# A change to a kernel

A Trainium2 kernel in raw Bass. Each change is traced through the code before it is run; then its result is given, and at the end why.

## The inputs

From the reference program:

~~~python
kernel_name = 'mk_vit_tower_d1_tok_img1024_r4_cdf952'
~~~

The reference program's inputs, by name, type and shape:

~~~text
x: float32 [16, 3, 256, 256]
L0_tok_scharr: float32 [2, 1, 3, 3]
L0_attn_W_dq: float32 [256, 64]
L0_attn_W_uq: float32 [64, 256]
L0_attn_W_dkv: float32 [256, 64]
L0_attn_W_uk: float32 [64, 256]
L0_attn_W_uv: float32 [64, 256]
L0_attn_W_o: float32 [256, 256]
L0_ffn_weight: float32 [256, 256]
~~~

## The kernel

This version passes the check below. Parts that the changes do not touch are left out, as marked.

~~~python
import concourse.bass as bass
from concourse import mybir
from contextlib import ExitStack
F32 = mybir.dt.float32
BF16 = mybir.dt.bfloat16
ALU = mybir.AluOpType
ACT = mybir.ActivationFunctionType
AX = mybir.AxisListType
P = 128
IMAGES = 16
CH = 3
S = 256
D = 256
T = S // P
DC = 64
H = 16
DK = D // H
GRAY = (0.2989, 0.587, 0.114)
EPS = 1e-5
TAPS = 3
FILTERS = 2
RB = 32
NB = S // RB
RI = RB + TAPS - 1
KC = TAPS * RI
FOOT = TAPS * RB
ROW_LOADS = TAPS + RI - RB
W2 = D + 2
PARTS = 3
SLOTS = 2 * PARTS
SLOTS_OF_PART = (slice(0, 5, 4), slice(1, 6, 4), slice(2, 4))
PRODUCTS = 6
FROM_Q = ((0, 0), (1, 0), (0, 2))
FROM_K = ((4, 1), (4, 1), (3, 1))
OPERAND_LOADS = len(FROM_Q) + len(FROM_K)
KQ = PRODUCTS * DK
BL = 32
STEPS = S // BL - 1
KB = KQ + STEPS
KM = KB + PARTS
G = 4
NG = H // G
HALF = H // T
VW = 32
NQ = S // VW
MASK = -3.0e38
SCALE = DK ** -0.5
FIRST = -4
LAST = IMAGES + 2
H_RING = 5
V_RING = 4
ST_RING = 3
ON_VECTOR = 2
def live(n):
    return 0 <= n < IMAGES
def upto(n):
    return min(max(n + 1, 0), IMAGES)
def head_of(g, i):
    return (g // 2) * HALF + g % 2 + 2 * i
def need(engine, semaphore, count):
    if count > 0:
        engine.wait_ge(semaphore, count)
def build(nc, x, scharr, w_dq, w_uq, w_dkv, w_uk, w_uv, w_o, w_ffn, out):
    gray_dram = nc.dram_tensor("gray_padded", [IMAGES, S + 2, W2], F32, kind="Internal").ap()
    parts_dram = nc.dram_tensor("qk_parts", [IMAGES, SLOTS, T, P, S], BF16, kind="Internal").ap()
    with ExitStack() as ctx:
        def sb(name, shape, dt=F32):
            return ctx.enter_context(nc.sbuf_tensor(name, shape, dt))
        def sem(name):
            return ctx.enter_context(nc.semaphore(name))
# ... lines 71 to 91 left out
        signs = sb("signs", [P, T, D])
# ... lines 93 to 130 left out
        bank = ctx.enter_context(nc.psum_tensor("bank", [P, 8, 512], F32))
# ... lines 132 to 145 left out
        ps_w = bank[:, 7, :].rearrange("p (c o) -> p c o", c=T)
# ... lines 147 to 154 left out
        out_in = sem("out_in")
# ... lines 156 to 163 left out
        signed = sem("signed")
        turned = sem("turned")
# ... lines 166 to 171 left out
        parts_out = [sem(f"parts_out{i}") for i in range(2)]
        third_out = [sem(f"third_out{i}") for i in range(2)]
# ... lines 174 to 180 left out
        abs_done = sem("abs_done")
# ... lines 182 to 190 left out
        xt_copied = sem("xt_copied")
        c_done = sem("c_done")
        c_copied = sem("c_copied")
        qk_done = sem("qk_done")
        v_done = sem("v_done")
        v_copied = sem("v_copied")
        part0_done = sem("part0_done")
        rest_done = sem("rest_done")
# ... lines 199 to 202 left out
        max_hi_done = sem("max_hi_done")
# ... lines 204 to 208 left out
        k1_done = sem("k1_done")
# ... lines 210 to 212 left out
        o_turned = sem("o_turned")
# ... lines 214 to 217 left out
        y_done = sem("y_done")
# ... lines 219 to 226 left out
        yt_copied = sem("yt_copied")
        ffn_done = sem("ffn_done")
        z_done = sem("z_done")
        block = ctx.enter_context(nc.Block())
        @block.sync
        def _(sp):
            def load_x(n):
                need(sp, gray_done, upto(n - 2))
                sp.dma_start(x_sb[:, n % 2, :, :, :],
                             x[n:n + 1].rearrange("a c (t p) w -> p (a c) t w", p=P)
                             ).then_inc(x_in[n % 2], 16)
# ... lines 238 to 258 left out
            def store_slots(n, slots, done):
                sp.dma_start(parts_dram[n:n + 1, slots].rearrange("a c t p s -> p (a c t) s"),
                             parts[:, n % 2, slots, :, :].rearrange("p c t s -> p (c t) s")).then_inc(done, 16)
            def store_parts(n):
                sp.wait_ge(part1_done, n + 1)
                for slots in (slice(0, 2), slice(4, 6)):
                    store_slots(n, slots, parts_out[n % 2])
            def store_third(n):
                sp.wait_ge(part2_done, n + 1)
                store_slots(n, SLOTS_OF_PART[2], third_out[n % 2])
            def load_operands(n, groups):
                slot = T * P * S
                for hf in range(T):
                    for j in groups:
                        for st, (first, stride) in ((q_st, FROM_Q[j]), (k_st, FROM_K[j])):
                            sp.dma_start(st[j * 2 * DK:(j + 1) * 2 * DK, n % ST_RING, hf, :, :],
                                         bass.AP(parts_dram.tensor, (n * SLOTS + first) * slot + hf * P * S,
                                                 [[HALF * S, DK], [stride * slot, 2], [1, HALF * S]])
                                         ).then_inc(st_in[n % ST_RING], 16)
            def load_early(n):
                sp.wait_ge(parts_out[n % 2], 2 * 16 * (n // 2 + 1))
                need(sp, k1_done, NG * (n - ST_RING + 1))
                load_operands(n, (0, 1))
            def load_late(n):
                sp.wait_ge(third_out[n % 2], 16 * (n // 2 + 1))
                load_operands(n, (2,))
            def store_z(n):
                need(sp, z_done, n + 1)
                sp.dma_start(out[n:n + 1].rearrange("a (t p) d -> p (a t) d", p=P),
                             z[:, n % 2, :, :]).then_inc(z_out[n % 2], 16)
            def load_taps():
                sp.dma_start(taps_row[:, :, :, :].rearrange("p f y x -> p (f y x)"),
# ... lines 291 to 297 left out
            def load_projections():
                sp.dma_start(w_c[:, :, 0:DC], w_dq.rearrange("(t p) c -> p t c", p=P)).then_inc(weights_in, 16)
                sp.dma_start(w_c[:, :, DC:2 * DC], w_dkv.rearrange("(t p) c -> p t c", p=P)
                             ).then_inc(weights_in, 16)
                sp.dma_start(raw_qk[0:DC, :], w_uq).then_inc(up_in, 16)
                sp.dma_start(raw_qk[DC:2 * DC, :], w_uk).then_inc(up_in, 16)
                sp.dma_start(w_v[DC:2 * DC, :], w_uv).then_inc(weights_in, 16)
            def load_outputs():
                sp.dma_start(raw_w[:, :, :], w_ffn.rearrange("(t p) i -> p t i", p=P)).then_inc(ffn_in, 16)
                sp.dma_start(w_out[:, :, :], w_o.rearrange("(t p) n -> p t n", p=P)).then_inc(out_in, 16)
            load_x(0)
            load_taps()
# ... lines 310 to 314 left out
            sp.dma_start(q_st[KQ:KB, :, :, :, :].rearrange("p n t h s -> p (n t h) s"),
                         steps_q[:, :].unsqueeze(1).to_broadcast([STEPS, ST_RING * H, S])).then_inc(steps_in, 16)
            sp.dma_start(k_st[KQ:KM, :, :, :, :].rearrange("p n t h s -> p (n t h) s"),
                         steps_k[:, :].unsqueeze(1).to_broadcast([STEPS + PARTS, ST_RING * H, S])
                         ).then_inc(steps_in, 16)
            for i in range(FIRST, LAST + 1):
                if live(i + 1):
                    store_parts(i + 1)
                    load_early(i + 1)
                    store_third(i + 1)
                    load_late(i + 1)
                if live(i - 3):
                    store_z(i - 3)
                if live(i + 5) and i > FIRST:
                    load_x(i + 5)
                if live(i + 4):
                    store_gray(i + 4)
                    load_rows(i + 4)
                if i == -4:
                    load_projections()
                if i == -3:
                    load_outputs()
            for s in range(2):
                sp.wait_ge(z_out[s], 16 * IMAGES // 2)
        @block.gpsimd
        def _(pool):
            def draw_diagonals():
                for dx in range(TAPS):
                    if dx:
# ... lines 344 to 377 left out
            def sum_edges(n):
                pool.wait_ge(abs_done, T * (n + 1))
                need(pool, y_done, upto(n - H_RING))
                need(pool, xn_done, T * upto(n - H_RING))
                pool.tensor_tensor(h_ring[:, n % H_RING, :, :], edge[:, :, 0, :], edge[:, :, 1, :],
                                   ALU.add).then_inc(h_done, 1)
            def scale_x(n):
                pool.wait_ge(mv_done, T * (n + 1))
                need(pool, xn_done, T * n)
                pool.tensor_scalar(var[:, :], mv[:, :, 1], EPS, None, ALU.add).then_inc(var_done, 1)
                pool.tensor_scalar(less[:, :], mv[:, :, 0], -1.0, None, ALU.mult).then_inc(less_done, 1)
                pool.wait_ge(var_done, n + 1)
                pool.tensor_tensor(rstd[:, :], var[:, :], power[:, :], ALU.pow).then_inc(rstd_done, 1)
                pool.wait_ge(rstd_done, n + 1)
                pool.wait_ge(less_done, n + 1)
                pool.tensor_tensor(shift[:, :], less[:, :], rstd[:, :], ALU.mult).then_inc(shift_done, 1)
            def scale_y(n):
                pool.wait_ge(mv2_done, T * (n + 1))
                need(pool, yn_done, T * n)
                pool.tensor_scalar(var2[:, :], mv2[:, :, 1], EPS, None, ALU.add).then_inc(var2_done, 1)
                pool.tensor_scalar(less2[:, :], mv2[:, :, 0], -1.0, None, ALU.mult).then_inc(less2_done, 1)
                pool.wait_ge(var2_done, n + 1)
                pool.tensor_tensor(rstd2[:, :], var2[:, :], power[:, :], ALU.pow).then_inc(rstd2_done, 1)
                pool.wait_ge(rstd2_done, n + 1)
                pool.wait_ge(less2_done, n + 1)
                pool.tensor_tensor(shift2[:, :], less2[:, :], rstd2[:, :], ALU.mult).then_inc(shift2_done, 1)
            def third_part(n):
                pool.wait_ge(part1_done, n + 1)
                pool.tensor_tensor(parts[:, n % 2, SLOTS_OF_PART[2], :, :], rest[:, :, :, :],
                                   parts[:, n % 2, SLOTS_OF_PART[1], :, :],
                                   ALU.subtract).then_inc(part2_done, 1)
# ... lines 409 to 423 left out
            def normalize(n, c):
                k = T * n + c + 1
                pool.wait_ge(recip_done, k)
                need(pool, at_done, k - T)
                pool.tensor_tensor(attn[:, c, :, :, :].rearrange("p q x d -> p x q d"), u[:, c, :, :, 0:DK],
                                   recip[:, c, :, :].unsqueeze(3).to_broadcast([P, 2, NQ, DK]),
                                   ALU.mult).then_inc(attn_done, 1)
# ... lines 431 to 445 left out
            pool.memset(v_ring[:, :, :, :, DK:VW], 1.0).then_inc(ones_set, 1)
            pool.wait_ge(drawn, 2 * TAPS + 4)
            pool.wait_ge(ones_set, 1)
            for i in range(FIRST, LAST + 1):
                if live(i - 1):
                    cut_max(i - 1, 1)
                if live(i + 2):
                    sum_edges(i + 2)
                    scale_x(i + 2)
                if live(i - 2):
                    normalize(i - 2, 1)
                if live(i + 1) and i + 1 >= ON_VECTOR:
                    third_part(i + 1)
                if live(i):
                    cut_max(i, 0)
                if live(i - 1):
                    normalize(i - 1, 0)
                if live(i - 2):
                    scale_y(i - 2)
        @block.scalar
        def _(act):
            def first_gray(n):
                act.wait_ge(x_in[n % 2], 16 * (n // 2 + 1))
                need(act, gray_out[n % 2], 16 * (n // 2))
                nc.scalar.activation(gray[:, n % 2, :, 1:D + 1], x_sb[:, n % 2, 0, :, :],
                                     ACT.Copy, scale=GRAY[0]).then_inc(red_done, 1)
            def both_edges(n):
                need(act, h_done, n)
                for t in range(T):
                    act.wait_ge(filters_done, T * n + t + 1)
                    nc.scalar.activation(edge[:, t, :, :], ps_edge[:, t, :, :], ACT.Abs).then_inc(abs_done, 1)
            def normalize_x(n):
                act.wait_ge(shift_done, n + 1)
                need(act, xt_done, n)
                for t in range(T):
                    nc.scalar.activation(xn[:, t, :], h_ring[:, n % H_RING, t, :], ACT.Identity,
                                         bias=shift[:, t:t + 1], scale=rstd[:, t:t + 1]).then_inc(xn_done, 1)
            def copy_xt(n):
                act.wait_ge(xt_done, n + 1)
                need(act, c_done, n)
                nc.scalar.copy(xn_t[:, :, :], ps_xt).then_inc(xt_copied, 1)
            def copy_c(n):
                act.wait_ge(c_done, n + 1)
                need(act, v_done, n)
                nc.scalar.copy(c_t[:, :], ps_c).then_inc(c_copied, 1)
            def first_part(n):
                need(act, parts_out[n % 2], 2 * 16 * (n // 2))
                need(act, third_out[n % 2], 16 * (n // 2))
                act.wait_ge(qk_done, n + 1)
                for i in (1, 0):
                    nc.scalar.copy(parts[:, n % 2, 4 * i, :, :], ps_qk[i]).then_inc(part0_done, 1)
            def second_part(n):
                act.wait_ge(rest_done, 2 * (n + 1))
                nc.scalar.copy(parts[:, n % 2, SLOTS_OF_PART[1], :, :], rest[:, :, :, :]).then_inc(part1_done, 1)
            def copy_v(n):
                act.wait_ge(v_done, n + 1)
                act.wait_ge(ones_set, 1)
                need(act, o_done, NG * upto(n - V_RING))
                nc.scalar.copy(v_ring[:, n % V_RING, :, :, 0:DK],
                               ps_v.rearrange("p t (h d) -> p t h d", d=DK)).then_inc(v_copied, 1)
            def copy_max_rows(n, hf):
                act.wait_ge(mt_done, 2 * n + hf + 1)
                need(act, row_in[0], 16 * (n + hf))
                need(act, row_in[1], 16 * n)
                nc.scalar.copy(top_rows[:, :], ps_mt[0:PARTS * HALF, 0:S]).then_inc(mt_copied, 1)
                act.wait_ge(mt_copied, 2 * n + hf + 1)
                act.dma_start(q_st[KB:KM, n % ST_RING, hf, :, :], top_rows[:, :]).then_inc(row_in[hf], 16)
            def exp_first(n, g):
                at = NG * n + g
                act.wait_ge(k0_done, at + 1)
                need(act, o_done, at - NG + 1)
                nc.scalar.activation(probs[:, g, :, 0:S].rearrange("p h (b s) -> p b h s", b=T), ps_k0, ACT.Exp, scale=SCALE).then_inc(exp0_done, 1)
            def exp_second(n, g):
                at = NG * n + g
                act.wait_ge(k1_done, at + 1)
                nc.scalar.activation(probs[:, g, :, S:S + P], ps_k1, ACT.Exp, scale=SCALE).then_inc(exp1_done, 1)
            def normalize_y(n):
                act.wait_ge(shift2_done, n + 1)
                need(act, yt_done, n)
                for t in range(T):
                    nc.scalar.activation(yn[:, t, :], y[:, n % 2, t, :], ACT.Identity,
                                         bias=shift2[:, t:t + 1], scale=rstd2[:, t:t + 1]).then_inc(yn_done, 1)
            def copy_yt(n):
                act.wait_ge(yt_done, n + 1)
                need(act, ffn_done, n)
                nc.scalar.copy(yn_t[:, :, :], ps_yt).then_inc(yt_copied, 1)
            act.wait_ge(warmed, 1)
            nc.scalar.activation(first[:, :], first[:, :], ACT.Copy)
            act.wait_ge(bordered, 1)
            for i in range(FIRST, LAST + 1):
                if live(i - 1):
                    exp_first(i - 1, 0)
                    exp_second(i - 1, 0)
                if live(i + 1):
                    second_part(i + 1)
                    copy_v(i + 1)
                if live(i - 1):
                    copy_max_rows(i - 1, 1)
                if live(i - 3):
                    copy_yt(i - 3)
                if live(i + 2):
                    normalize_x(i + 2)
                if live(i - 1):
                    exp_first(i - 1, 1)
                    exp_second(i - 1, 1)
                if live(i + 4):
                    first_gray(i + 4)
                if live(i + 2):
                    copy_xt(i + 2)
                if live(i - 1):
                    exp_first(i - 1, 2)
                    exp_second(i - 1, 2)
                if live(i):
                    copy_max_rows(i, 0)
                if live(i + 2):
                    copy_c(i + 2)
                if live(i - 1):
                    exp_first(i - 1, 3)
                    exp_second(i - 1, 3)
                if live(i + 2) and i < 0:
                    first_part(i + 2)
                if live(i + 3):
                    both_edges(i + 3)
                if live(i + 2) and i >= 0:
                    first_part(i + 2)
                if live(i - 2):
                    normalize_y(i - 2)
        @block.vector
        def _(dve):
            def make_band():
                dve.wait_ge(taps_in, (1 + RI - RB) * 16)
                for dx in range(TAPS):
                    shift_rows = slice(dx * RB, (dx + 1) * RB)
# ... lines 579 to 595 left out
            def make_up():
                dve.wait_ge(up_in, 2 * 16)
                nc.vector.tensor_copy(w_qk[:, :, :, :],
                                      raw_qk[:, :].rearrange("p (t h d) -> p t d h", t=T, d=DK)
                                      ).then_inc(up_ready, 1)
            def make_signs():
                dve.wait_ge(ffn_in, 16)
                nc.vector.tensor_scalar(above[:, :, :], raw_w[:, :, :], 0.0, None, ALU.is_gt).then_inc(compared, 1)
                dve.wait_ge(compared, 1)
                nc.vector.scalar_tensor_tensor(signs[:, :, :], raw_w[:, :, :], 0.0, above[:, :, :],
                                               ALU.is_lt, ALU.subtract).then_inc(signed, 1)
            def copy_signs():
                dve.wait_ge(turned, 1)
                nc.vector.tensor_scalar(w_sign[:, :, :], ps_w, -1.0, None, ALU.mult).then_inc(sign_ready, 1)
            def rest_of_gray(n):
                g = gray[:, n % 2, :, 1:D + 1]
                dve.wait_ge(red_done, n + 1)
                nc.vector.scalar_tensor_tensor(g, x_sb[:, n % 2, 1, :, :], GRAY[1], g,
                                               ALU.mult, ALU.add).then_inc(green_done, 1)
                dve.wait_ge(green_done, n + 1)
                nc.vector.scalar_tensor_tensor(g, x_sb[:, n % 2, 2, :, :], GRAY[2], g,
                                               ALU.mult, ALU.add).then_inc(gray_done, 1)
            def measure_h(n):
                dve.wait_ge(h_done, n + 1)
                for t in range(T):
                    nc.vector.bn_stats(stats[:, t, :], h_ring[:, n % H_RING, t, :]).then_inc(stats_done, 1)
                need(dve, shift_done, n)
                for t in range(T):
                    dve.wait_ge(stats_done, T * n + t + 1)
                    nc.vector.bn_aggr(mv[:, t, :], stats[:, t, :]).then_inc(mv_done, 1)
            def rest_of_parts(n):
                need(dve, part2_done, n)
                for k, i in enumerate((1, 0)):
                    dve.wait_ge(part0_done, 2 * n + k + 1)
                    nc.vector.tensor_tensor(rest[:, i, :, :], ps_qk[i], parts[:, n % 2, 4 * i, :, :],
                                            ALU.subtract).then_inc(rest_done, 1)
            def third_part(n):
                dve.wait_ge(part1_done, n + 1)
                nc.vector.tensor_tensor(parts[:, n % 2, SLOTS_OF_PART[2], :, :], rest[:, :, :, :],
                                        parts[:, n % 2, SLOTS_OF_PART[1], :, :],
                                        ALU.subtract).then_inc(part2_done, 1)
            def max_hi(n, g):
                if g % 2 == 0:
                    need(dve, cut[1], 2 * n - 1 + g // 2)
                dve.wait_ge(hi_done, NG * n + g + 1)
                nc.vector.tensor_reduce(top[:, 1, g // 2, :, g % 2], ps_hi.rearrange("p b h s -> p h b s"), AX.XY, ALU.max,
                                        negate=True).then_inc(max_hi_done, 1)
            def max_lo(n, g):
                dve.wait_ge(lo_done, NG * n + g + 1)
                nc.vector.tensor_reduce(top[:, 0, g // 2, :, g % 2], ps_lo, AX.X, ALU.max,
                                        negate=True).then_inc(max_lo_done, 1)
            def turn_values(n, g):
                c, x = g // 2, g % 2
                dve.wait_ge(o_done, NG * n + g + 1)
                need(dve, attn_done, T * (n - 1) + c + 1)
                nc.vector.transpose(u[:, c, x, :, :].rearrange("p q d -> p (q d)"), ps_o).then_inc(o_turned, 1)
            def invert(n, c):
                dve.wait_ge(o_turned, NG * n + 2 * c + 2)
                nc.vector.reciprocal(recip[:, c, :, :], u[:, c, :, :, DK]).then_inc(recip_done, 1)
            def turn_attn(n, c):
                dve.wait_ge(attn_done, T * n + c + 1)
                need(dve, proj_done, n - 1)
                nc.vector.transpose(a_t[:, n % 2, c, :],
                                    attn[:, c, :, :, :].rearrange("p q x d -> p (q x d)")).then_inc(at_done, 1)
            def add_y(n):
                dve.wait_ge(proj_done, n + 1)
                need(dve, yn_done, T * (n - 1))
                nc.vector.tensor_tensor(y[:, n % 2, :, :], ps_y, h_ring[:, n % H_RING, :, :],
                                        ALU.add).then_inc(y_done, 1)
                dve.wait_ge(y_done, n + 1)
                for t in range(T):
                    nc.vector.bn_stats(stats2[:, t, :], y[:, n % 2, t, :]).then_inc(stats2_done, 1)
                need(dve, shift2_done, n)
                for t in range(T):
                    dve.wait_ge(stats2_done, T * n + t + 1)
                    nc.vector.bn_aggr(mv2[:, t, :], stats2[:, t, :]).then_inc(mv2_done, 1)
            def add_z(n):
                dve.wait_ge(ffn_done, n + 1)
                need(dve, z_out[n % 2], 16 * (n // 2))
                nc.vector.tensor_tensor(z[:, n % 2, :, :], ps_z, y[:, n % 2, :, :], ALU.add).then_inc(z_done, 1)
            nc.vector.memset(first[:, :], 0.0).then_inc(warmed, 1)
            for i in range(FIRST, LAST + 1):
                if live(i + 1):
                    rest_of_parts(i + 1)
                    if i + 1 < ON_VECTOR:
                        third_part(i + 1)
                if live(i + 2) and i < 2:
                    measure_h(i + 2)
                if live(i):
                    max_hi(i, 0)
                if live(i - 2):
                    turn_values(i - 2, 3)
                    invert(i - 2, 1)
                if live(i + 2) and i >= 2:
                    measure_h(i + 2)
                if live(i):
                    max_lo(i, 0)
                if i == -2:
                    make_up()
                if i == -1:
                    make_signs()
                if live(i):
                    max_hi(i, 1)
                if live(i - 1):
                    turn_values(i - 1, 0)
                if live(i):
                    max_lo(i, 1)
                if live(i - 2):
                    turn_attn(i - 2, 1)
                if i == 0:
                    copy_signs()
                if live(i + 4):
                    rest_of_gray(i + 4)
                if i == -4:
                    make_band()
                if live(i - 3):
                    add_z(i - 3)
                if live(i):
                    max_hi(i, 2)
                if live(i - 1):
                    turn_values(i - 1, 1)
                    invert(i - 1, 0)
                if live(i):
                    max_lo(i, 2)
                if live(i - 2):
                    add_y(i - 2)
                if live(i):
                    max_hi(i, 3)
                if live(i - 1):
                    turn_values(i - 1, 2)
                    turn_attn(i - 1, 0)
                if live(i):
                    max_lo(i, 3)
        @block.tensor
        def _(pe):
            two = G // 2
            def turn(dst, src, done):
                for c in range(T):
                    for t in range(T):
                        last = nc.tensor.transpose(dst[:, c, t * P:(t + 1) * P],
                                                   src[:, t, c * P:(c + 1) * P], ident[:, :])
                last.then_inc(done, 1)
            def product(dst, src_t, w, done):
                for t in range(T):
                    for c in range(T):
                        last = nc.tensor.matmul(dst[:, t, :], src_t[:, c, t * P:(t + 1) * P], w[:, c, :],
                                                start=(c == 0), stop=(c == T - 1))
                last.then_inc(done, 1)
            def filters(n):
                pe.wait_ge(rows_in[n % 2], ROW_LOADS * 16 * (n // 2 + 1))
                need(pe, max_hi_done, NG * upto(n - 3))
                need(pe, abs_done, T * n)
                for t in range(T):
                    for f in range(FILTERS):
                        for b in range(P // RB):
                            last = nc.tensor.matmul(ps_edge[b * RB:(b + 1) * RB, t, f, :], band[0:KC, f, :],
                                                    rows[0:KC, n % 2, t * (P // RB) + b, :],
                                                    start=True, stop=True)
                    last.then_inc(filters_done, 1)
            def turn_x(n):
                pe.wait_ge(xn_done, T * (n + 1))
                need(pe, o_turned, NG * upto(n - 4) + (1 if live(n - 3) else 0))
                need(pe, rest_done, 2 * n)
                turn(ps_xt, xn, xt_done)
            def compress(n):
                pe.wait_ge(xt_copied, n + 1)
                need(pe, o_turned, NG * upto(n - 4) + (2 if live(n - 3) else 0))
                for c in range(T):
                    last = nc.tensor.matmul(ps_c, w_c[:, c, :], xn_t[:, c, :], start=(c == 0), stop=(c == T - 1))
                last.then_inc(c_done, 1)
            def expand_qk(n):
                pe.wait_ge(c_copied, n + 1)
                need(pe, o_turned, NG * upto(n - 4) + (3 if live(n - 3) else 0))
                need(pe, v_copied, upto(n - 1))
                need(pe, y_done, upto(n - 4))
                for t in range(T):
                    for i, low in ((0, 0), (1, DC)):
                        last = nc.tensor.matmul(ps_qk[i][:, t, :],
                                                w_qk[low:low + DC, t, :, :].rearrange("p d h -> p (d h)"),
                                                c_t[low:low + DC, :], start=True, stop=True)
                last.then_inc(qk_done, 1)
            def expand_v(n):
                pe.wait_ge(c_copied, n + 1)
                pe.wait_ge(rest_done, 2 * (n + 1))
                for t in range(T):
                    last = nc.tensor.matmul(ps_v[:, t, :], c_t[DC:2 * DC, t * P:(t + 1) * P], w_v[DC:2 * DC, :],
                                            start=True, stop=True)
                last.then_inc(v_done, 1)
# ... lines 784 to 789 left out
            def hi_scores(n, g):
                q = q_st[0:KB, n % ST_RING, g // 2, :, :]
                k = k_st[0:KB, n % ST_RING, g // 2, :, :]
                if g == 0:
                    pe.wait_ge(st_in[n % ST_RING], T * OPERAND_LOADS * 16 * (n // ST_RING + 1))
                need(pe, max_hi_done, NG * n + g)
                if g == 0:
                    need(pe, abs_done, T * upto(n + 2))
                for i in range(G):
                    hh = g % 2 + 2 * i
                    for b in range(T):
                        nc.tensor.matmul(ps_hi[:, b, i, :], q[:, hh, P:S], k[:, hh, b * P:(b + 1) * P],
                                         start=(i == 0), stop=(i == G - 1 and b == 0), skip_group_check=True)
                mask_blocks(ps_hi[:, 1, :, :], mask_qk, hi_done)
            def lo_scores(n, g):
                q = q_st[0:KB, n % ST_RING, g // 2, :, :]
                k = k_st[0:KB, n % ST_RING, g // 2, :, :]
                need(pe, max_lo_done, NG * n + g)
                for i in range(G):
                    hh = g % 2 + 2 * i
                    nc.tensor.matmul(ps_lo[:, i, :], q[:, hh, 0:P], k[:, hh, 0:P],
                                     start=(i == 0), stop=False, skip_group_check=True)
                mask_blocks(ps_lo, mask_qk, lo_done)
            def key_scores_first(n, g):
                q = q_st[0:KM, n % ST_RING, g // 2, :, :]
                k = k_st[0:KM, n % ST_RING, g // 2, :, :]
                if g % 2 == 0:
                    pe.wait_ge(row_in[g // 2], 16 * (n + 1))
                need(pe, exp0_done, NG * n + g)
                for i in range(G):
                    hh = g % 2 + 2 * i
                    for b in range(T):
                        nc.tensor.matmul(ps_k0[:, b, i, :], k[:, hh, 0:P], q[:, hh, b * P:(b + 1) * P],
                                         start=(i == 0), stop=(i == G - 1 and b == 1), skip_group_check=True)
                mask_blocks(ps_k0[:, 0, :, :], mask_kq, k0_done)
# ... lines 825 to 837 left out
            def values(n, g):
                at = NG * n + g
                if g == 0:
                    pe.wait_ge(v_copied, n + 1)
                pe.wait_ge(exp1_done, at + 1)
                need(pe, o_turned, at)
                if g == 0:
                    need(pe, yt_copied, upto(n - 2))
                if g == 1:
                    need(pe, xt_copied, upto(n + 3))
                if g == 2:
                    need(pe, c_copied, upto(n + 3))
                if g == 3:
                    need(pe, rest_done, 2 * upto(n + 3))
                for i in range(G):
                    nc.tensor.matmul(ps_o[i * VW:(i + 1) * VW, :], v_ring[:, n % V_RING, 0, head_of(g, i), :],
                                     probs[:, g, i, 0:S], start=True, stop=False, skip_group_check=True)
                for i in range(G):
                    last = nc.tensor.matmul(ps_o[i * VW:(i + 1) * VW, P:S],
                                            v_ring[:, n % V_RING, 1, head_of(g, i), :],
# ... lines 858 to 860 left out
            def turn_max(n, hf):
                pe.wait_ge(cut[3], 2 * n + hf + 1)
                if hf:
                    need(pe, exp1_done, NG * n + 1)
                else:
                    need(pe, exp1_done, NG * upto(n - 2) + (3 if live(n - 1) else 0))
                need(pe, mt_copied, 2 * n + hf)
                for t in range(T):
                    last = nc.tensor.transpose(ps_mt[0:PARTS * HALF, t * P:(t + 1) * P],
                                               top_parts[:, t, :, :].rearrange("p c h -> p (c h)"),
                                               ident_bf[:, :])
                last.then_inc(mt_done, 1)
            def project(n):
                pe.wait_ge(at_done, T * (n + 1))
                need(pe, z_done, upto(n - 1))
                need(pe, v_copied, upto(n + 3))
                product(ps_y, a_t[:, n % 2, :, :], w_out, proj_done)
            def turn_y(n):
                pe.wait_ge(yn_done, T * (n + 1))
                need(pe, o_turned, NG * upto(n + 1))
                turn(ps_yt, yn, yt_done)
            def feed_forward(n):
                pe.wait_ge(yt_copied, n + 1)
                need(pe, v_copied, upto(n + 4))
                product(ps_z, yn_t, w_sign, ffn_done)
            pe.wait_ge(drawn, 2 * TAPS + 4)
            pe.wait_ge(band_ready, 1)
            for i in range(FIRST, LAST + 1):
                if live(i - 1):
                    key_scores_first(i - 1, 0)
                    key_scores_second(i - 1, 0)
                if i == 0:
                    pe.wait_ge(steps_in, 32)
                if live(i):
                    hi_scores(i, 0)
                    lo_scores(i, 0)
                if live(i - 2):
                    values(i - 2, 3)
                if live(i + 1):
                    expand_v(i + 1)
                if live(i - 1):
                    turn_max(i - 1, 1)
                if live(i - 3):
                    turn_y(i - 3)
                if live(i - 1):
                    key_scores_first(i - 1, 1)
                    key_scores_second(i - 1, 1)
                if live(i):
                    hi_scores(i, 1)
                    lo_scores(i, 1)
                if live(i - 1):
                    values(i - 1, 0)
                if i == 0:
                    pe.wait_ge(signed, 1)
                    pe.wait_ge(v_copied, 2)
                    turn(ps_w, signs, turned)
                if live(i - 3):
                    feed_forward(i - 3)
                if live(i + 2):
                    turn_x(i + 2)
                if live(i - 1):
                    key_scores_first(i - 1, 2)
                    key_scores_second(i - 1, 2)
                if live(i):
                    hi_scores(i, 2)
                    lo_scores(i, 2)
                if live(i - 1):
                    values(i - 1, 1)
                if i == 2:
                    pe.wait_ge(out_in, 16)
                if live(i - 2):
                    project(i - 2)
                if live(i):
                    turn_max(i, 0)
                if i == -2:
                    pe.wait_ge(up_ready, 1)
                    pe.wait_ge(weights_in, 3 * 16)
                if live(i + 2):
                    compress(i + 2)
                if live(i - 1):
                    key_scores_first(i - 1, 3)
                    key_scores_second(i - 1, 3)
                if live(i):
                    hi_scores(i, 3)
                    lo_scores(i, 3)
                if live(i - 1):
                    values(i - 1, 2)
                if i == 0:
                    pe.wait_ge(sign_ready, 1)
                if live(i + 2) and i < 0:
                    expand_qk(i + 2)
                if live(i + 3):
                    filters(i + 3)
                if live(i + 2) and i >= 0:
                    expand_qk(i + 2)
_INS = ['x', 'L0_tok_scharr', 'L0_attn_W_dq', 'L0_attn_W_uq', 'L0_attn_W_dkv', 'L0_attn_W_uk',
        'L0_attn_W_uv', 'L0_attn_W_o', 'L0_ffn_weight']
def kernel(**inputs):
    import numpy as _np
    import concourse.bacc as _bacc
    from concourse import mybir as _mybir
# ... lines 962 to 964 left out
    for name in _INS:
        a = _np.ascontiguousarray(inputs[name])
        arrays[f"in_{name}"] = a
        args.append(nc.dram_tensor(f"in_{name}", a.shape, _mybir.dt.from_np(a.dtype), kind="ExternalInput").ap())
    out = nc.dram_tensor("out_dram", (IMAGES, S, D), F32, kind="ExternalOutput").ap()
# ... lines 970 to 973 left out
~~~

## The check

Each version is built for the chip and then run in the instruction-level simulator with its race detector on. The run must end, and the outputs must be finite and agree with the reference within bounds. A version can fail by a data race, a semaphore race, a deadlock, NaN or inf, wrong values, a read of memory that it has not written, or a refusal by the build. The simulator fills memory that was never written with NaN and refuses most reads of bytes that still belong to an earlier tile.

## Change 1, to the kernel above

~~~diff
--- before.py
+++ after.py
@@ -45,9 +45,9 @@
 NQ = S // VW
 MASK = -3.0e38
 SCALE = DK ** -0.5
-FIRST = -4
-LAST = IMAGES + 2
-H_RING = 5
+FIRST = -5
+LAST = IMAGES + 3
+H_RING = 6
 V_RING = 4
 ST_RING = 3
 ON_VECTOR = 2
@@ -266,22 +266,18 @@
             def store_third(n):
                 sp.wait_ge(part2_done, n + 1)
                 store_slots(n, SLOTS_OF_PART[2], third_out[n % 2])
-            def load_operands(n, groups):
+            def load_operands(n):
                 slot = T * P * S
+                sp.wait_ge(parts_out[n % 2], 2 * 16 * (n // 2 + 1))
+                sp.wait_ge(third_out[n % 2], 16 * (n // 2 + 1))
+                need(sp, k1_done, NG * (n - ST_RING + 1))
                 for hf in range(T):
-                    for j in groups:
+                    for j in range(len(FROM_Q)):
                         for st, (first, stride) in ((q_st, FROM_Q[j]), (k_st, FROM_K[j])):
                             sp.dma_start(st[j * 2 * DK:(j + 1) * 2 * DK, n % ST_RING, hf, :, :],
                                          bass.AP(parts_dram.tensor, (n * SLOTS + first) * slot + hf * P * S,
                                                  [[HALF * S, DK], [stride * slot, 2], [1, HALF * S]])
                                          ).then_inc(st_in[n % ST_RING], 16)
-            def load_early(n):
-                sp.wait_ge(parts_out[n % 2], 2 * 16 * (n // 2 + 1))
-                need(sp, k1_done, NG * (n - ST_RING + 1))
-                load_operands(n, (0, 1))
-            def load_late(n):
-                sp.wait_ge(third_out[n % 2], 16 * (n // 2 + 1))
-                load_operands(n, (2,))
             def store_z(n):
                 need(sp, z_done, n + 1)
                 sp.dma_start(out[n:n + 1].rearrange("a (t p) d -> p (a t) d", p=P),
@@ -319,21 +315,22 @@
                          ).then_inc(steps_in, 16)
             for i in range(FIRST, LAST + 1):
                 if live(i + 1):
-                    store_parts(i + 1)
-                    load_early(i + 1)
-                    store_third(i + 1)
-                    load_late(i + 1)
-                if live(i - 3):
-                    store_z(i - 3)
-                if live(i + 5) and i > FIRST:
-                    load_x(i + 5)
+                    load_operands(i + 1)
                 if live(i + 4):
                     store_gray(i + 4)
+                if live(i + 6) and i > FIRST:
+                    load_x(i + 6)
+                if live(i + 4):
                     load_rows(i + 4)
                 if i == -4:
                     load_projections()
                 if i == -3:
                     load_outputs()
+                if live(i - 4):
+                    store_z(i - 4)
+                if live(i + 2):
+                    store_parts(i + 2)
+                    store_third(i + 2)
             for s in range(2):
                 sp.wait_ge(z_out[s], 16 * IMAGES // 2)
         @block.gpsimd
@@ -449,19 +446,19 @@
             for i in range(FIRST, LAST + 1):
                 if live(i - 1):
                     cut_max(i - 1, 1)
-                if live(i + 2):
-                    sum_edges(i + 2)
-                    scale_x(i + 2)
                 if live(i - 2):
                     normalize(i - 2, 1)
-                if live(i + 1) and i + 1 >= ON_VECTOR:
-                    third_part(i + 1)
+                if live(i - 3):
+                    scale_y(i - 3)
                 if live(i):
                     cut_max(i, 0)
+                if live(i + 3):
+                    sum_edges(i + 3)
+                    scale_x(i + 3)
                 if live(i - 1):
                     normalize(i - 1, 0)
-                if live(i - 2):
-                    scale_y(i - 2)
+                if live(i + 2) and i + 2 >= ON_VECTOR:
+                    third_part(i + 2)
         @block.scalar
         def _(act):
             def first_gray(n):
@@ -536,40 +533,37 @@
                 if live(i - 1):
                     exp_first(i - 1, 0)
                     exp_second(i - 1, 0)
-                if live(i + 1):
-                    second_part(i + 1)
-                    copy_v(i + 1)
-                if live(i - 1):
                     copy_max_rows(i - 1, 1)
-                if live(i - 3):
-                    copy_yt(i - 3)
                 if live(i + 2):
-                    normalize_x(i + 2)
+                    copy_c(i + 2)
                 if live(i - 1):
                     exp_first(i - 1, 1)
                     exp_second(i - 1, 1)
-                if live(i + 4):
-                    first_gray(i + 4)
+                if live(i - 3):
+                    normalize_y(i - 3)
                 if live(i + 2):
-                    copy_xt(i + 2)
-                if live(i - 1):
-                    exp_first(i - 1, 2)
-                    exp_second(i - 1, 2)
-                if live(i):
-                    copy_max_rows(i, 0)
-                if live(i + 2):
-                    copy_c(i + 2)
-                if live(i - 1):
-                    exp_first(i - 1, 3)
-                    exp_second(i - 1, 3)
-                if live(i + 2) and i < 0:
                     first_part(i + 2)
                 if live(i + 3):
                     both_edges(i + 3)
-                if live(i + 2) and i >= 0:
-                    first_part(i + 2)
-                if live(i - 2):
-                    normalize_y(i - 2)
+                if live(i - 1):
+                    exp_first(i - 1, 2)
+                    exp_second(i - 1, 2)
+                if live(i + 2):
+                    second_part(i + 2)
+                    copy_v(i + 2)
+                if live(i - 3):
+                    copy_yt(i - 3)
+                if live(i):
+                    copy_max_rows(i, 0)
+                if live(i + 3):
+                    normalize_x(i + 3)
+                if live(i - 1):
+                    exp_first(i - 1, 3)
+                    exp_second(i - 1, 3)
+                if live(i + 5):
+                    first_gray(i + 5)
+                if live(i + 3):
+                    copy_xt(i + 3)
         @block.vector
         def _(dve):
             def make_band():
@@ -675,25 +669,25 @@
                 nc.vector.tensor_tensor(z[:, n % 2, :, :], ps_z, y[:, n % 2, :, :], ALU.add).then_inc(z_done, 1)
             nc.vector.memset(first[:, :], 0.0).then_inc(warmed, 1)
             for i in range(FIRST, LAST + 1):
-                if live(i + 1):
-                    rest_of_parts(i + 1)
-                    if i + 1 < ON_VECTOR:
-                        third_part(i + 1)
-                if live(i + 2) and i < 2:
-                    measure_h(i + 2)
+                if live(i - 3):
+                    add_y(i - 3)
                 if live(i):
                     max_hi(i, 0)
                 if live(i - 2):
                     turn_values(i - 2, 3)
                     invert(i - 2, 1)
-                if live(i + 2) and i >= 2:
-                    measure_h(i + 2)
                 if live(i):
                     max_lo(i, 0)
+                if live(i + 4):
+                    rest_of_gray(i + 4)
+                if i == -4:
+                    make_band()
                 if i == -2:
                     make_up()
                 if i == -1:
                     make_signs()
+                if live(i - 4):
+                    add_z(i - 4)
                 if live(i):
                     max_hi(i, 1)
                 if live(i - 1):
@@ -702,30 +696,28 @@
                     max_lo(i, 1)
                 if live(i - 2):
                     turn_attn(i - 2, 1)
+                if live(i + 2):
+                    rest_of_parts(i + 2)
+                    if i + 2 < ON_VECTOR:
+                        third_part(i + 2)
+                if live(i):
+                    max_hi(i, 2)
+                if live(i - 1):
+                    turn_values(i - 1, 1)
+                    invert(i - 1, 0)
+                if live(i):
+                    max_lo(i, 2)
+                if live(i + 3):
+                    measure_h(i + 3)
+                if live(i):
+                    max_hi(i, 3)
+                if live(i - 1):
+                    turn_values(i - 1, 2)
+                    turn_attn(i - 1, 0)
+                if live(i):
+                    max_lo(i, 3)
                 if i == 0:
                     copy_signs()
-                if live(i + 4):
-                    rest_of_gray(i + 4)
-                if i == -4:
-                    make_band()
-                if live(i - 3):
-                    add_z(i - 3)
-                if live(i):
-                    max_hi(i, 2)
-                if live(i - 1):
-                    turn_values(i - 1, 1)
-                    invert(i - 1, 0)
-                if live(i):
-                    max_lo(i, 2)
-                if live(i - 2):
-                    add_y(i - 2)
-                if live(i):
-                    max_hi(i, 3)
-                if live(i - 1):
-                    turn_values(i - 1, 2)
-                    turn_attn(i - 1, 0)
-                if live(i):
-                    max_lo(i, 3)
         @block.tensor
         def _(pe):
             two = G // 2
@@ -743,7 +735,7 @@
                 last.then_inc(done, 1)
             def filters(n):
                 pe.wait_ge(rows_in[n % 2], ROW_LOADS * 16 * (n // 2 + 1))
-                need(pe, max_hi_done, NG * upto(n - 3))
+                need(pe, max_hi_done, NG * upto(n - 4) + (2 if live(n - 3) else 0))
                 need(pe, abs_done, T * n)
                 for t in range(T):
                     for f in range(FILTERS):
@@ -754,20 +746,22 @@
                     last.then_inc(filters_done, 1)
             def turn_x(n):
                 pe.wait_ge(xn_done, T * (n + 1))
-                need(pe, o_turned, NG * upto(n - 4) + (1 if live(n - 3) else 0))
+                need(pe, o_turned, NG * upto(n - 5) + (3 if live(n - 4) else 0))
                 need(pe, rest_done, 2 * n)
+                need(pe, yt_copied, upto(n - 6))
                 turn(ps_xt, xn, xt_done)
             def compress(n):
                 pe.wait_ge(xt_copied, n + 1)
-                need(pe, o_turned, NG * upto(n - 4) + (2 if live(n - 3) else 0))
+                need(pe, o_turned, NG * upto(n - 4))
                 for c in range(T):
                     last = nc.tensor.matmul(ps_c, w_c[:, c, :], xn_t[:, c, :], start=(c == 0), stop=(c == T - 1))
                 last.then_inc(c_done, 1)
             def expand_qk(n):
                 pe.wait_ge(c_copied, n + 1)
-                need(pe, o_turned, NG * upto(n - 4) + (3 if live(n - 3) else 0))
+                need(pe, o_turned, NG * upto(n - 4) + (1 if live(n - 3) else 0))
                 need(pe, v_copied, upto(n - 1))
-                need(pe, y_done, upto(n - 4))
+                need(pe, y_done, upto(n - 5))
+                need(pe, z_done, upto(n - 6))
                 for t in range(T):
                     for i, low in ((0, 0), (1, DC)):
                         last = nc.tensor.matmul(ps_qk[i][:, t, :],
@@ -793,8 +787,8 @@
                 if g == 0:
                     pe.wait_ge(st_in[n % ST_RING], T * OPERAND_LOADS * 16 * (n // ST_RING + 1))
                 need(pe, max_hi_done, NG * n + g)
-                if g == 0:
-                    need(pe, abs_done, T * upto(n + 2))
+                if g in (0, 2):
+                    need(pe, abs_done, T * upto(n + (3 if g else 2)))
                 for i in range(G):
                     hh = g % 2 + 2 * i
                     for b in range(T):
@@ -842,13 +836,13 @@
                 pe.wait_ge(exp1_done, at + 1)
                 need(pe, o_turned, at)
                 if g == 0:
+                    need(pe, c_copied, upto(n + 3))
+                if g == 1:
+                    need(pe, rest_done, 2 * upto(n + 3))
+                if g == 2:
                     need(pe, yt_copied, upto(n - 2))
-                if g == 1:
-                    need(pe, xt_copied, upto(n + 3))
-                if g == 2:
-                    need(pe, c_copied, upto(n + 3))
                 if g == 3:
-                    need(pe, rest_done, 2 * upto(n + 3))
+                    need(pe, xt_copied, upto(n + 4))
                 for i in range(G):
                     nc.tensor.matmul(ps_o[i * VW:(i + 1) * VW, :], v_ring[:, n % V_RING, 0, head_of(g, i), :],
                                      probs[:, g, i, 0:S], start=True, stop=False, skip_group_check=True)
@@ -872,16 +866,17 @@
                 last.then_inc(mt_done, 1)
             def project(n):
                 pe.wait_ge(at_done, T * (n + 1))
-                need(pe, z_done, upto(n - 1))
-                need(pe, v_copied, upto(n + 3))
+                need(pe, z_done, upto(n - 2))
+                need(pe, v_copied, upto(n + 4))
                 product(ps_y, a_t[:, n % 2, :, :], w_out, proj_done)
             def turn_y(n):
                 pe.wait_ge(yn_done, T * (n + 1))
-                need(pe, o_turned, NG * upto(n + 1))
+                need(pe, o_turned, NG * upto(n + 1) + (2 if live(n + 2) else 0))
+                need(pe, rest_done, 2 * upto(n + 5))
                 turn(ps_yt, yn, yt_done)
             def feed_forward(n):
                 pe.wait_ge(yt_copied, n + 1)
-                need(pe, v_copied, upto(n + 4))
+                need(pe, y_done, upto(n + 1))
                 product(ps_z, yn_t, w_sign, ffn_done)
             pe.wait_ge(drawn, 2 * TAPS + 4)
             pe.wait_ge(band_ready, 1)
@@ -896,63 +891,61 @@
                     lo_scores(i, 0)
                 if live(i - 2):
                     values(i - 2, 3)
-                if live(i + 1):
-                    expand_v(i + 1)
-                if live(i - 1):
-                    turn_max(i - 1, 1)
-                if live(i - 3):
-                    turn_y(i - 3)
-                if live(i - 1):
-                    key_scores_first(i - 1, 1)
-                    key_scores_second(i - 1, 1)
-                if live(i):
-                    hi_scores(i, 1)
-                    lo_scores(i, 1)
-                if live(i - 1):
-                    values(i - 1, 0)
-                if i == 0:
-                    pe.wait_ge(signed, 1)
-                    pe.wait_ge(v_copied, 2)
-                    turn(ps_w, signs, turned)
-                if live(i - 3):
-                    feed_forward(i - 3)
-                if live(i + 2):
-                    turn_x(i + 2)
-                if live(i - 1):
-                    key_scores_first(i - 1, 2)
-                    key_scores_second(i - 1, 2)
-                if live(i):
-                    hi_scores(i, 2)
-                    lo_scores(i, 2)
-                if live(i - 1):
-                    values(i - 1, 1)
-                if i == 2:
-                    pe.wait_ge(out_in, 16)
-                if live(i - 2):
-                    project(i - 2)
-                if live(i):
-                    turn_max(i, 0)
                 if i == -2:
                     pe.wait_ge(up_ready, 1)
                     pe.wait_ge(weights_in, 3 * 16)
                 if live(i + 2):
                     compress(i + 2)
-                if live(i - 1):
-                    key_scores_first(i - 1, 3)
-                    key_scores_second(i - 1, 3)
-                if live(i):
-                    hi_scores(i, 3)
-                    lo_scores(i, 3)
-                if live(i - 1):
-                    values(i - 1, 2)
-                if i == 0:
+                if live(i - 4):
+                    feed_forward(i - 4)
+                if live(i - 1):
+                    turn_max(i - 1, 1)
+                if live(i - 1):
+                    key_scores_first(i - 1, 1)
+                    key_scores_second(i - 1, 1)
+                if live(i):
+                    hi_scores(i, 1)
+                    lo_scores(i, 1)
+                if live(i - 1):
+                    values(i - 1, 0)
+                if i == 1:
                     pe.wait_ge(sign_ready, 1)
-                if live(i + 2) and i < 0:
+                if live(i + 2):
                     expand_qk(i + 2)
                 if live(i + 3):
                     filters(i + 3)
-                if live(i + 2) and i >= 0:
-                    expand_qk(i + 2)
+                if live(i - 1):
+                    key_scores_first(i - 1, 2)
+                    key_scores_second(i - 1, 2)
+                if live(i):
+                    hi_scores(i, 2)
+                    lo_scores(i, 2)
+                if live(i - 1):
+                    values(i - 1, 1)
+                if live(i + 2):
+                    expand_v(i + 2)
+                if live(i - 3):
+                    turn_y(i - 3)
+                if live(i):
+                    turn_max(i, 0)
+                if live(i - 1):
+                    key_scores_first(i - 1, 3)
+                    key_scores_second(i - 1, 3)
+                if live(i):
+                    hi_scores(i, 3)
+                    lo_scores(i, 3)
+                if live(i - 1):
+                    values(i - 1, 2)
+                if i == 0:
+                    pe.wait_ge(signed, 1)
+                    pe.wait_ge(v_copied, 3)
+                    turn(ps_w, signs, turned)
+                if i == 2:
+                    pe.wait_ge(out_in, 16)
+                if live(i - 2):
+                    project(i - 2)
+                if live(i + 3):
+                    turn_x(i + 3)
 _INS = ['x', 'L0_tok_scharr', 'L0_attn_W_dq', 'L0_attn_W_uq', 'L0_attn_W_dkv', 'L0_attn_W_uk',
         'L0_attn_W_uv', 'L0_attn_W_o', 'L0_ffn_weight']
 def kernel(**inputs):
~~~

### Trace

1. The hunks, in order.
- Constants: FIRST -5, LAST 19, `H_RING = 6`.
- SP: `load_operands(n)` merged behind `parts_out`, `third_out`, `k1_done`. Loop order: operands i+1, gray i+4, x i+6, rows i+4, z i-4, parts i+2.
- Pool: sum_edges/scale_x at i+3, scale_y at i-3, third_part at i+2, reordered.
- ACT: parts/v at i+2, normalize_x/copy_xt at i+3, first_gray at i+5, normalize_y at i-3.
- DVE: add_y i-3, add_z i-4, rest_of_parts i+2, measure_h i+3; copy_signs last.
- PE waits: filters, turn_x, compress, expand_qk, hi_scores, values, project, turn_y, feed_forward; then the PE order, with `ps_w` moved to the end of i=0.

2. PSUM placement. Lines 132 to 154 are mostly left out; only `ps_w` in bank 7 is printed. The old waits imply a picture: ps_qk[1], ps_o, ps_xt, ps_c, ps_yt share one bank (A); ps_qk[0], ps_v, ps_y, ps_z, ps_w share bank 7 (B); ps_edge shares with ps_hi; ps_mt with ps_k1. With two banks for hi and two for k0, one for lo, one for k1, this totals eight. The Trainium skill's PSUM page says engines must be kept apart by bank × quadrant, so each handover needs a wait.

3. Bank A, PE order in trip i: o(i-2,3), c(i+2), o(i-1,0), qk1(i+2), o(i-1,1), yt(i-3), o(i-1,2), xt(i+3). Trip i=5:
- values(3,3): xt(7) precedes; `need(pe, xt_copied, upto(n + 4))` = 8. Covers it.
- compress(7): `NG * upto(n - 4)` = 16, all of image 3.
- values(4,0): c_copied upto(7) = 8.
- expand_qk(7): 16 + 1 = 17, o(4,0).
- values(4,1): rest_done 16, image 7.
- turn_y(2): `NG * upto(3) + 2` = 18, o(4,1), and rest_done 16.
- values(4,2): yt_copied upto(2) = 3.
- turn_x(8): `NG * upto(3) + 3` = 19, o(4,2); yt_copied upto(2) = 3; rest_done 16.
Every handover is matched exactly. First trips: turn_x(0) at i=-3 needs nothing; compress(0) at -2 waits xt_copied 1; turn_x(1) waits rest_done 2. Tail: i=17, values(15,3) follows o(15,2), held by `need(pe, o_turned, at)`; turn_y(14) asks 64, which values(15,3) has just made possible. At i=18 turn_y(15) asks 64 again.

4. Bank B order: z(i-4), qk0(i+2), v(i+2), y(i-2). Trip 5: feed_forward(1) waits y_done upto(2) = 3, the previous project(2). Does losing `v_copied` expose v(6)? project(2) at i=4 already waited v_copied upto(6) = 7. expand_qk(7): z_done upto(1) = 2, y_done upto(2) = 3, v_copied upto(6) = 7. expand_v waits rest_done 16. project(3): v_copied 8, z_done upto(1) = 2. At i=19 feed_forward(15) asks y_done 16, clamped correctly. The last project(15) at 17 asks z_done 14, matching z(13).

5. ps_w: at the end of i=0, `pe.wait_ge(v_copied, 3)` covers expand_v(2). project(-2) is not live. The next B write is expand_qk(3) at i=1, after `sign_ready`; copy_signs is last in DVE trip 0. turn_x(3), which comes between, uses bank A. The sign weights are first read at i=4, by feed_forward(0).

6. ps_hi/ps_edge: hi(5,0), hi(5,1), edge(8), hi(5,2). filters(8) asks max_hi_done `4*upto(4) + 2` = 22, both groups read. hi_scores(5,2) asks abs_done `2*upto(8)` = 18. ps_mt/ps_k1 order is k1(0), mt, k1(1), k1(2), mt, k1(3), unchanged; the waits inside key_scores_second are left out, but their counts were made for this order.

7. SBUF slots. h_ring slot n%6: sum_edges(8) at i=5 replaces image 2; `y_done, upto(2)` = 3, supplied by add_y(2), first in DVE trip 5. Extra space is 2 KiB per partition. v_ring: copy_v(7) replaces image 3 and waits o_done 16, values(3,3) earlier in PE trip 5. y slots: add_y(2) replaces y(0); yn_done 2 covers ACT, add_z(0) ran in DVE trip 4, and z_done 1 was required by project(2) behind `proj_done`. rest: rest_of_parts(7) waits part2_done 7. parts: first_part(7) waits both stores of image 5. c_t: copy_c(7) waits v_done 7. a_t: turn_attn(4,0) waits proj_done 3. yn and yn_t wait yt_done and ffn_done.

8. Deadlock through trip 5, in ACT order. copy_max_rows(4,1) needs PE past compress(7) and feed_forward(1): o_turned 16 comes from DVE after add_y(2) and max_hi(5,0), both fed by earlier PE work. copy_c(7) follows. normalize_y(2) needs Pool's scale_y(2), placed after normalize(3,1), whose recip comes from DVE's early invert. first_part(7) needs expand_qk(7): o_turned 17 lies after rest_of_gray(9) (red from ACT trip 4), add_z(1) and max_hi(5,1). Is hi(5,1) ahead of expand_qk on PE? Yes. both_edges(8) needs filters(8), next on PE, and rows from SP trip 4.

9. second_part(7) needs rest_of_parts(7), after turn_attn(3,1), available. copy_v needs expand_v(7), behind hi(5,2), whose abs_done 18 ACT gave before exp group 2. copy_yt(2) needs turn_y, whose o_turned 18 comes after max_hi(5,2). copy_max_rows(5,0) needs cut_max(5,0), which Pool reaches before sum_edges(8); its inner waits are left out, though its inputs are DVE groups 0 and 1. normalize_x(8) needs measure_h(8), before max_hi(5,3), with h_done from sum_edges(8). exp group 3 follows turn_max(5,0). copy_xt(8) needs turn_x: project(3) wants at_done 8 and v_copied 8, both earlier; o_turned 19 precedes turn_attn(4,0). That last wants normalize(4,0), after scale_x(8) on Pool, and measure_h(8) was earlier on DVE. No cycle.

10. SP trip 5: load_operands(6) needs stores issued in trip 4 and k1_done 16, PE trip 4. Gray 9 comes from DVE trip 5; load_x(11) needs gray_done 10, the same image. Parts 7 come late in the trip, after everything they depend on. Does load_x skip an image? The old loop's first load was image 2; the new one gives i=-4, image 2, so the left-out prologue's set stays complete. first_gray(0) runs at i=-5, rest_of_gray(0) at -4 before make_band, releasing PE. `z_out`'s final count is still 8 stores per slot.

11. Semaphore ambiguity: could `parts_out[n % 2]` be met by a mixture? The wait is for all 32 of an image, and the next same-parity store comes two trips later, after that wait on SP. third_out likewise. The DMA page's caution, that two DMAs in flight sharing a semaphore blur partial counts, does not apply because each wait equals everything issued. For x_in, load_x(11) follows gray_done 10, so ACT's wait for image 9 has passed.

12. Weighing: no printed handover lacks a wait and no loop of waits was found. The riskiest new access is turn_x(n) writing bank A at the end of a trip beside ps_yt and ps_o; `need(pe, yt_copied, upto(n - 6))` and the o_turned count with 3 close it. Remaining doubt lies in left-out waits and views. The forecast is a pass.

Verdict before the run: it passes the check (chance of passing: 88 in 100).

### Result

The version failed with a data race.

~~~text
PsumBankConflict: PSUM bank conflict (core 0): PE WRITE(bank) and the earlier DVE READ(bank) both use PSUM bank 7, partitions 0-31, and nothing orders them: the earlier instruction is DVE instruction #496 and engine PE is only synchronized with DVE instructions through #495.
Prior Instruction I-3655 : DVE TensorTensor wait:S[z_out0]>=112 out=[dt.float32@z_set:[[1024, 128], [1, 512]]] in=[dt.float32@bank_set+3584:[[4096, 128], [1, 512]], dt.float32@y_set:[[1024, 128], [1, 512]]] op=AluOpType.add  update:S[z_done]++1
Current Instruction I-8457 :  PE Matmult wait:S[y_done]>=16 out=[dt.float32@bank_set+3584:[[4096, 128], [1, 256]]] in=[dt.float32@w_sign_set:[[512, 128], [1, 256]], dt.float32@yn_t_set:[[512, 128], [1, 128]]] start_tensor_calc=True stop_tensor_calc=False tile_size=(128, 128) tile_position=(0, 0) 
~~~

## Trying a fix

The earlier instruction is `add_z(14)`: its `z_out0` wait is 112 = 16 * 7, and it reads `ps_z` in bank 7. The matmul is `feed_forward(15)`, whose `upto(n + 1)` clamps to `y_done` 16. Images 14 and 15 are fed forward in trips 18 and 19. The last `project`, of image 15, ran in trip 17 and asked only for `z_done` 14. `y_done` 16 comes from `add_y(15)`, first in DVE trip 18, before `add_z(14)` in that trip. So replacing the bank guard by `y_done` left nothing that orders this write after that read. In earlier trips a `project` between two `feed_forward` calls carried the `z_done` wait. A repair must demand `z_done` n before `feed_forward(n)`; a `project` wait cannot reach the tail. At the other tail handover, `turn_y(15)` already follows `feed_forward(14)`'s wait for `yt_copied` 15.

~~~diff
--- before.py
+++ after.py
@@ -878,4 +878,5 @@
                 pe.wait_ge(yt_copied, n + 1)
                 need(pe, y_done, upto(n + 1))
+                need(pe, z_done, n)
                 product(ps_z, yn_t, w_sign, ffn_done)
             pe.wait_ge(drawn, 2 * TAPS + 4)
~~~

`feed_forward(15)` now waits for `z_done` 15, which `add_z(14)` gives after its read of bank 7. Up to image 14 the count is already met, because `project(n + 1)` asked for `z_done` n. There is no cycle: `add_z(14)` needs `ffn_done` 15 from PE trip 18 and a store of image 12 that was issued earlier. No buffer grows. A second tail fault or a wrong value seen only after the run ends is the remaining risk, and looks small. Chance of passing: 93 in 100.

The patched version passed the check.

The run confirms that the added wait closes the bank 7 race; the patched version was not run on a chip. It cures the fault: for images up to 14 the count is already met, and only `feed_forward(15)` gains an order. No part of the change is given up, and no other printed place needs mending. One reading in the try is false: replacing the guard did not take this order away, since `v_copied` at `upto(n + 4)` never ordered `feed_forward(15)` after `add_z(14)`.

## Why change 1 failed

A matmul that starts a new output in a bank × quadrant must be ordered after the reader, on another engine, of the output directly before it there, by its own wait or by an earlier one on PE. The Trainium skill's PSUM page gives the reason.

Before the change `project(n)` asked for z_done `upto(n - 1)` one trip before `feed_forward(n)`, so `project(15)` asked for 15 and covered `add_z(14)`. What protected z was that wait. The change set the fault off by moving `feed_forward` one trip further behind `project` and lowering the count to `upto(n - 2)`: the last `project` then comes too early to cover the last z.

For n up to 14 the new y_done wait would itself have been enough: count n + 2 comes from `add_y(n + 1)` in trip n + 4, after `add_z(n - 1)` in trip n + 3. For n = 15 the clamp lowers the count from 17 to 16, and this order is lost.

By the skill's page a chip does not arbitrate such an overlap: it raises an error and spoils reads. A chip would be exposed to harm whenever the two overlap (not run).

The trace in hindsight. Step 4 went wrong. It wrote "At i=19 feed_forward(15) asks y_done 16, clamped correctly" and did not pursue that wait. Its question was which y or v write the wait covered; it did not ask who still reads the previous z. In a middle trip other matmuls into bank 7 stand between two z products. After i = 17 none does: `project(i - 2)`, `expand_qk(i + 2)` and `expand_v(i + 2)` are all dead, so z(14) at i = 18 and z(15) at i = 19 follow each other directly.

The same step printed the deciding number, "project(15) at 17 asks z_done 14, matching z(13)", which leaves z(14) open. Setting that beside the DVE order, `add_y(i - 3)` before `add_z(i - 4)`, shows the gap.

Step 12's "no printed handover lacks a wait" was therefore false. Step 2's reading that ps_z lies in bank 7 held. The patched version keeps the new order of the stages and adds only the wait that step 4 should have asked for.

To carry over. When a software pipeline's stages are shifted and a wait is clamped by `upto`, list each shared bank's users again for the last trips, where middle users drop out. Check that each writer is ordered, by its own wait or an earlier one, after the reader of the write that now directly precedes it, here z after z.
